# A change to a kernel

A Trainium2 kernel in raw Bass. Each change is traced through the code before it is run; then its result is given, and at the end why.

## The inputs

The reference program's inputs, by name, type and shape:

~~~text
L0_attn_a_x: float32 [1, 2048, 128]
L0_attn_a_Wq: float32 [128, 128]
L0_attn_a_Wk: float32 [128, 128]
L0_attn_a_Wv: float32 [128, 128]
L0_attn_b_Wq: float32 [128, 128]
L0_attn_b_bq: float32 [128]
L0_attn_b_Wk: float32 [128, 128]
L0_attn_b_bk: float32 [128]
L0_attn_b_Wv: float32 [128, 128]
L0_attn_b_bv: float32 [128]
L0_attn_b_Wp: float32 [128, 128]
L0_attn_b_bp: float32 [128]
L0_ffn_Wr: float32 [128, 8]
L0_ffn_br: float32 [8]
L0_ffn_W1: float32 [8, 128, 512]
L0_ffn_b1: float32 [8, 512]
L0_ffn_W2: float32 [8, 512, 128]
L0_ffn_b2: float32 [8, 128]
L1_attn_a_in_proj_w: float32 [512, 128]
L1_attn_a_conv_w: float32 [256, 1, 4]
L1_attn_a_conv_b: float32 [256]
L1_attn_a_x_proj_w: float32 [64, 256]
L1_attn_a_dt_proj_w: float32 [256, 64]
L1_attn_a_dt_proj_b: float32 [256]
L1_attn_a_A_log: float32 [256]
L1_attn_a_D: float32 [256]
L1_attn_a_out_proj_w: float32 [128, 256]
L1_attn_b_W_DQ: float32 [128, 32]
L1_attn_b_b_DQ: float32 [32]
L1_attn_b_W_UQ: float32 [32, 1024]
L1_attn_b_b_UQ: float32 [1024]
L1_attn_b_W_DKV: float32 [128, 32]
L1_attn_b_b_DKV: float32 [32]
L1_attn_b_W_UK: float32 [32, 1024]
L1_attn_b_b_UK: float32 [1024]
L1_attn_b_W_UV: float32 [32, 1024]
L1_attn_b_b_UV: float32 [1024]
L1_attn_b_W_QR: float32 [32, 256]
L1_attn_b_b_QR: float32 [256]
L1_attn_b_W_KR: float32 [128, 32]
L1_attn_b_b_KR: float32 [32]
L1_attn_b_W_O: float32 [1024, 128]
L1_attn_b_b_O: float32 [128]
L1_ffn_kernel: float32 [128, 128]
L1_ffn_bias: float32 [128]
L1_ffn_a: float32 [128, 16]
L1_ffn_b: float32 [16, 128]
L2_attn_a_W_in: float32 [128, 512]
L2_attn_a_conv_w: float32 [256, 1, 3]
L2_attn_a_conv_b: float32 [256]
L2_attn_a_W_B: float32 [256, 16]
L2_attn_a_W_C: float32 [256, 16]
L2_attn_a_A: float32 [16]
L2_attn_a_D: float32 [256]
L2_attn_a_W_out: float32 [256, 128]
L2_attn_b_wq: float32 [16, 128, 8]
L2_attn_b_bq: float32 [16, 1, 8]
L2_attn_b_wk: float32 [16, 128, 8]
L2_attn_b_bk: float32 [16, 1, 8]
L2_attn_b_wv: float32 [16, 128, 8]
L2_attn_b_bv: float32 [16, 1, 8]
L2_attn_b_wo: float32 [128, 128]
L2_attn_b_bo: float32 [128]
L2_ffn_wi: float32 [512, 128]
L2_ffn_bi: float32 [512]
L2_ffn_wo: float32 [128, 512]
L2_ffn_bo: float32 [128]
L2_ffn_lora_A: float32 [8, 16, 128]
L2_ffn_lora_B: float32 [8, 512, 16]
L2_ffn_gate_w: float32 [8, 128]
L2_ffn_gate_b: float32 [8]
L3_attn_a_Wq: float32 [128, 128]
L3_attn_a_Wk: float32 [128, 128]
L3_attn_a_Wv: float32 [128, 128]
L3_attn_a_Wkl: float32 [128, 128]
L3_attn_a_Wvl: float32 [128, 128]
L3_attn_a_haar_Wk: float32 [4, 8, 8]
L3_attn_a_haar_Wv: float32 [4, 8, 8]
L3_attn_a_haar_scale: float32 [4]
L3_attn_a_Wg: float32 [128, 256]
L3_attn_a_bg: float32 [128]
L3_attn_a_Wgo: float32 [1, 128]
L3_attn_a_bgo: float32 [1]
L3_attn_a_Wo: float32 [128, 128]
L3_attn_a_bo: float32 [128]
L3_attn_b_w_qkv: float32 [128, 384]
L3_attn_b_w_out: float32 [128, 128]
L3_attn_b_b_out: float32 [128]
L3_attn_b_mask_logits: float32 [5]
L3_ffn_gate_w: float32 [128, 8]
L3_ffn_gate_b: float32 [8]
L3_ffn_w1: float32 [8, 128, 512]
L3_ffn_b1: float32 [8, 512]
L3_ffn_w2: float32 [8, 512, 128]
L3_ffn_b2: float32 [8, 128]
~~~

## The kernel

This version passes the check below. Parts that the changes do not touch are left out, as marked.

~~~python
from contextlib import ExitStack
import numpy as np
import concourse.bass as bass
from concourse import mybir
F32 = mybir.dt.float32
BF16 = mybir.dt.bfloat16
ACT = mybir.ActivationFunctionType
ALU = mybir.AluOpType
AX = mybir.AxisListType
P = 128
T = 2048
D = 128
NT = T // P
CW = 512
NC = T // CW
TPC = CW // P
EPS = 1e-5
NEG = -1e30
def chunk(c):
    return slice(c * CW, (c + 1) * CW)
def tile(i):
    return slice(i * P, (i + 1) * P)
class Chain:
    def __init__(self, eng, sem, base=0, at=0):
        self.eng, self.sem, self.base, self.n = eng, sem, base, at
# ... lines 26 to 29 left out
class Stage:
# ... lines 31 to 38 left out
    def sem(self, name):
        return self.nc.alloc_semaphore(f"{self.name}_{name}")
    def sb(self, name, shape, dt=F32):
        return self.stack.enter_context(self.nc.sbuf_tensor(f"{self.name}_{name}", shape, dt))
    def ps(self, name, shape, dt=F32):
        return self.stack.enter_context(self.nc.psum_tensor(f"{self.name}_{name}", shape, dt))
def residual_and_norm(g, pairs=None, bias=None, first=False):
    last = g.last
    nc, X, yT, nT, ident = g.nc, g.X, g.yT, g.nT, g.ident
    with Stage(g, "norm") as st:
# ... lines 49 to 56 left out
        xn_ready, fwd_ready, nT_ready, dve_done = (st.sem(n) for n in ("xn_ready", "fwd_ready", "nT_ready", "dve_done"))
# ... lines 58 to 133 left out
def project(g, name, jobs, weights):
    nc = g.nc
    NB = 8
    with Stage(g, name) as st:
        banks = [st.ps(f"bank{i}", [P, CW]) for i in range(NB)]
# ... lines 139 to 179 left out
def first_attention(g):
    nc, nT, yT, W = g.nc, g.nT, g.yT, g.W
    with Stage(g, "running_sum") as st:
        banks = [st.ps(f"v{c}", [P, CW]) for c in range(NC)]
        ones = st.sb("ones", [P, CW])
        prefix = st.sb("prefix", [P, T])
        v_ready, ones_ready, dve_done = st.sem("v_ready"), st.sem("ones_ready"), st.sem("dve_done")
# ... lines 187 to 213 left out
def route(g, weights, Wr, br, mode):
    nc, nT, W = g.nc, g.nT, g.W
    rows = {"gates": 24, "mask": 8, "pair": 19}[mode]
    with Stage(g, "route") as st:
# ... lines 218 to 224 left out
        logits_ready, dve_done, act_in, act_out = (st.sem(n) for n in ("logits_ready", "dve_done", "act_in", "act_out"))
# ... lines 226 to 398 left out
STACKS = 4
PSLOTS = 8
SBANKS = 3
# ... lines 402 to 416 left out
        for half in range((width + 1023) // 1024):
# ... lines 418 to 420 left out
def prepare_heads(g, qT, kT, Vt, Wv, bv, weights):
    nc, nT = g.nc, g.nT
    HALF = T // 2
    with Stage(g, "prepare") as st:
# ... lines 425 to 430 left out
        def half(x, i):
# ... lines 432 to 509 left out
def head_loop(g, Vt, causal):
    nc = g.nc
    groups, S = exp_steps(causal)
    units = max_units(causal)
    U = len(units)
    MAX_LEAD, TURN = MAX_LEADS[causal], TURNS[causal]
    with Stage(g, "heads") as st:
        sps = [st.ps(f"sps{i}", [P, CW]) for i in range(SBANKS)]
        mps = [st.ps(f"mps{i}", [P, 2 * CW]) for i in range(2)]
        ops = st.ps("ops", [P, CW])
# ... lines 520 to 525 left out
        mx = st.sb("mx", [P, NT, 2])
# ... lines 527 to 529 left out
        mT = [st.sb(f"mT{i}", [P, P], BF16) for i in range(2)]
        stack_in = [st.sem(f"stack_in{i}") for i in range(STACKS)]
        m_in = [st.sem(f"m_in{i}") for i in range(STACKS)]
# ... lines 533 to 537 left out
        o_out = [st.sem(f"o_out{i}") for i in range(2)]
# ... lines 539 to 541 left out
        with nc.Block() as block:
# ... lines 543 to 580 left out
            def _(pe):
                def max_unit(u, base, buf):
                    i, half, w, diag = units[u]
# ... lines 584 to 596 left out
                def product(j, h, s):
# ... lines 598 to 601 left out
                    for n, c, off in groups[j]:
                        ins = pe.matmul(ops[32 * c:32 * c + 32, off:CW], vh[s % 2][:, j, :], pslot[n % PSLOTS][:, 0:CW - off],
                                        start=(j == 0), stop=(j == (TPC * c + TPC - 1 if causal else NT - 1)),
                                        tile_position=(0, 32 * c))
                    ins.then_inc(pv_done, 1)
# ... lines 607 to 610 left out
                with pe.Fori(0, HEADS // STACKS) as k:
                    for s in range(STACKS):
                        h = k * STACKS + s
                        nxt = (s + 1) % STACKS
                        pe.wait_ge(m_in[s], k * 48 + 48)
                        pe.wait_ge(stack_in[nxt], k * LOADS + (2 * LOADS if nxt == 0 else LOADS))
                        u = 0
                        for j, group in enumerate(groups):
                            for x, (n, c, off) in enumerate(group):
                                if n >= SBANKS:
                                    pe.wait_ge(ex_done, h * S + (n - (SBANKS - 1)))
# ... lines 622 to 626 left out
                                ins.then_inc(sc_ready, 1)
                                if x == min(1, len(group) - 1) and j >= 1:
                                    product(j - 1, h, s)
                                if u == 0 and due(n):
                                    pe.wait_ge(m_copied, h + 1)
# ... lines 632 to 638 left out
            def _(act):
                act.wait_ge(m_turned, 1)
                act.activation(mT[0][:], tps, ACT.Identity).then_inc(m_copied, 1)
                with act.Fori(0, HEADS // STACKS) as k:
                    for s in range(STACKS):
                        h = k * STACKS + s
                        for j, group in enumerate(groups):
                            for n, c, off in group:
                                act.wait_ge(sc_ready, h * S + (n + 1))
                                if n >= PSLOTS:
                                    old = next(i for i, gr in enumerate(groups) if gr[0][0] <= n - PSLOTS <= gr[-1][0])
                                    act.wait_ge(pv_done, h * NT + (old + 1))
                                act.activation(pslot[n % PSLOTS][:, 0:CW - off], sps[n % SBANKS][:, 0:CW - off], ACT.Exp,
                                               scale=SCALE).then_inc(ex_done, 1)
                                if n == S - TURN + 1:
                                    act.wait_ge(m_turned, h + 2)
                                    act.wait_ge(m_in[s], k * 48 + 48)
                                    act.activation(mT[(s + 1) % 2][:], tps, ACT.Identity).then_inc(m_copied, 1)
            @block.vector
            def _(dve):
                LINKS = 7
                def take_max(u, base):
                    i, half, w, _d = units[u]
                    dve.wait_ge(mx_ready, base + (u + 1))
                    dve.tensor_reduce(mx[:, i, half:half + 1], mps[u % 2][:, 0:w], AX.X, ALU.max).then_inc(mx_taken, 1)
                def split_max(h, base_m, base_d):
                    ch = Chain(dve, dve_done, base=base_d)
                    dve.wait_ge(mx_taken, base_m + U)
# ... lines 667 to 670 left out
                    dve.nop().then_inc(m_split, 1)
                clear_stack(dve, cleared[0], qs[0], ks[0])
                dve.memset(mparts[:], 0.0).then_inc(mx_cleared, 1)
                dve.memset(mx[:], -3e38).then_inc(mx_cleared, 1)
# ... lines 675 to 680 left out
                with dve.Fori(0, HEADS // STACKS) as k:
                    for s in range(STACKS):
                        h = k * STACKS + s
                        dve.wait_ge(sc_ready, h * S + 1)
# ... lines 685 to 688 left out
                        dve.wait_ge(m_turned, h + 1)
                        split_max(h + 1, h * U + U, h * LINKS + LINKS)
                        dve.wait_ge(pv_done, h * NT + NT)
                        dve.wait_ge(osb_free, h + 1)
                        dve.tensor_copy(osb[s % 2][:], ops[:]).then_inc(o_copied, 1)
                        dve.wait_ge(o_copied, h + 1)
# ... lines 695 to 726 left out
def plain_attention(g):
    W, ready = g.W, g.loaded["L2b"]
    with ExitStack() as mem:
        Vt = mem.enter_context(g.nc.sbuf_tensor("L2b_v", [P, NT, D], F32))
# ... lines 731 to 735 left out
        head_loop(g, Vt, causal=False)
# ... lines 737 to 739 left out
def rotary_attention(g):
    nc, W, ready = g.nc, g.W, g.loaded["L0b"]
    with ExitStack() as mem:
        Vt = mem.enter_context(nc.sbuf_tensor("L0b_v", [P, NT, D], F32))
        with ExitStack() as inner:
            qT = inner.enter_context(nc.sbuf_tensor("L0b_qT", [P, T], F32))
            kT = inner.enter_context(nc.sbuf_tensor("L0b_kT", [P, T], F32))
            with Stage(g, "rotary") as st:
# ... lines 748 to 753 left out
                with nc.Block() as block:
# ... lines 755 to 758 left out
                    def rotate(eng, x, sw, done):
                        ch = Chain(eng, done)
                        eng.wait_ge(table_in, 32)
# ... lines 762 to 769 left out
        head_loop(g, Vt, causal=True)
# ... lines 771 to 774 left out
def filtered_attention(g):
    nc, W, ready = g.nc, g.W, g.loaded["L3b"]
    with ExitStack() as mem:
        Vt = mem.enter_context(nc.sbuf_tensor("L3b_v", [P, NT, D], F32))
# ... lines 779 to 805 left out
        head_loop(g, Vt, causal=False)
# ... lines 807 to 907 left out
def clipped_scan(g, e, u_both, states):
    nc = g.nc
    with Stage(g, "clipped") as st:
# ... lines 911 to 915 left out
        dve_done, pool_done, bound_done = st.sem("dve_done"), st.sem("pool_done"), st.sem("bound_done")
        both = u_both[:].rearrange("p i (b t) -> p i b t", t=BLK)
# ... lines 918 to 954 left out
def quantized_linear(g):
    nc, W, ready = g.nc, g.W, g.loaded["L1f"]
    if not g.l1f_made:
        g.l1f_made = True
        with Stage(g, "quantize") as st:
            q, rowmax = st.sb("q", [P, P]), st.sb("rowmax", [P, 1])
            scale, inv, top = st.sb("scale", [P, 1]), st.sb("inv", [P, 1]), st.sb("top", [1, 1])
            ps, ps2, ps3 = st.ps("turned", [1, P]), st.ps("spread", [P, 1]), st.ps("low_rank", [P, P])
            rows_ready, turned, top_ready, spread, done = (st.sem(n) for n in ("rows_ready", "turned", "top_ready", "spread", "done"))
            with nc.Block() as block:
                @block.tensor
                def _(pe):
# ... lines 967 to 971 left out
                    pe.matmul(ps2[:], g.W["ones_row"], top[:], start=True, stop=True).then_inc(spread, 1)
                @block.vector
                def _(dve):
                    ch = Chain(dve, done)
                    dve.wait_ge(ready, 16)
                    dve.tensor_reduce(rowmax[:], W["L1f_kernel"], AX.X, ALU.max, apply_absolute_value=True).then_inc(rows_ready, 1)
                    dve.wait_ge(turned, 1)
                    dve.tensor_reduce(top[:], ps[:], AX.X, ALU.max).then_inc(top_ready, 1)
# ... lines 980 to 1055 left out
def lora_experts(g):
# ... lines 1057 to 1059 left out
    with Stage(g, "lora") as st:
        aps, eps = st.ps("aps", [P, CW]), st.ps("eps", [P, CW])
        hps = [st.ps(f"hps{i}", [P, CW]) for i in range(3)]
        ops = [st.ps(f"ops{i}", [P, CW]) for i in range(2)]
# ... lines 1064 to 1072 left out
        with nc.Block() as block:
# ... lines 1074 to 1106 left out
            def _(act):
                for c in range(NC):
                    act.wait_ge(v_ready, c + 1)
                    act.activation(val[:, chunk(c)], vps[:], ACT.Identity).then_inc(v_copied, 1)
                    act.wait_ge(a_ready, c + 1)
                    act.activation(aT[:, chunk(c)], aps[:], ACT.Identity).then_inc(a_copied, 1)
# ... lines 1113 to 1140 left out
MLA_H, DC, DK = 8, 32, 128
MLA_SCALE = 1.0 / float(np.sqrt(DK + DC))
KC = 2 * DC
def latent_attention(g):
    nc, W, ready, nT = g.nc, g.W, g.loaded["L1b"], g.nT
    with Stage(g, "mla_mem") as mem:
        keys = mem.sb("keys", [P, T])
        Vt = mem.sb("Vt", [P, NT, 64])
        L = mem.sb("L", [DC + 1, MLA_H + 1, KC])
        Bm = mem.sb("Bm", [P, 2, D])
        ybias = mem.sb("ybias", [P, D])
        with Stage(g, "mla_loop_mem") as lm:
            cq = lm.sb("cq", [P, T])
            mrow = [lm.sb(f"mrow{i}", [P, T], BF16) for i in range(2)]
            minus = lm.sb("minus", [P, P], BF16)
            with Stage(g, "mla_clear") as st:
                with nc.Block() as block:
                    @block.vector
                    def _(dve):
                        dve.memset(cq[DC:64, :], 0.0)
                        dve.memset(cq[64:P, :], 0.0)
                    @block.gpsimd
                    def _(pool):
                        for t in mrow:
                            pool.memset(t[:], 0.0)
                        pool.memset(minus[:], -1.0)
            project(g, "latents", [Job(keys, [(W["L1b_Wk2"], nT)], W["L1b_bk2"]),
                                   Job(cq[0:DC + 1, :], [(W["L1b_Wq"], nT)], W["L1b_bq"])], ready)
            with Stage(g, "mla_prep") as st:
                vps = st.ps("vps", [P, NT, DC])
                gps = st.ps("gps", [DC + 1, MLA_H, DC])
# ... lines 1172 to 1174 left out
                with nc.Block() as block:
                    @block.tensor
                    def _(pe):
                        for i in range(NT):
                            ins = pe.matmul(vps[:, i, :], nT[:, tile(i)], W["L1b_Wk"][:, 0:DC], start=True, stop=True)
# ... lines 1180 to 1184 left out
                        for h in range(MLA_H):
                            q = 32 * (h % 4)
                            pe.matmul(bps[h // 4][q:q + 32, :], uv[:, h, :], wo[:, h, :], start=True, stop=True,
                                      tile_position=(0, q))
# ... lines 1189 to 1192 left out
                    def _(dve):
                        ch = Chain(dve, done)
                        ch.link(dve.memset(Vt[:], 0.0))
                        ch.link(dve.memset(Vt[:, :, DC:DC + 1], 1.0))
                        dve.wait_ge(v_ready, 1)
                        dve.tensor_tensor(Vt[:, :, 0:DC], vps[:], W["L1b_bkv"].unsqueeze(1).to_broadcast([P, NT, DC]), ALU.add)
                        dve.wait_ge(g_ready, 1)
                        rope = W["L1b_QR1"].rearrange("p (h j) -> p h j", h=MLA_H)
                        for src, dst, n in ((0, 0, MLA_H), (0, MLA_H, 1)):
                            dve.tensor_copy(L[:, dst:dst + n, 0:DC], gps[:, src:src + n, 0:DC])
                            dve.tensor_copy(L[:, dst:dst + n, DC:2 * DC], rope[:, src:src + n, :])
# ... lines 1204 to 1207 left out
            latent_head_loop(g, cq, keys, mrow, minus, Vt, L)
# ... lines 1209 to 1225 left out
                @block.tensor
                def _(pe):
                    pe.wait_ge(z_in, 32)
                    for i in range(2):
                        for c in range(NC):
                            pe.matmul(zps[i * NC + c][:], W["latent_rows"][:, i * P:(i + 1) * P], zr[:, chunk(c)],
                                      start=True, stop=True).then_inc(spread, 1)
                @block.vector
                def _(dve):
                    dve.wait_ge(z_in, 16)
                    dve.reciprocal(z[:], z[:]).then_inc(inverted, 1)
                    dve.wait_ge(pc_in, 32)
                    for i in range(2):
                        for c in range(NC):
                            dve.wait_ge(spread, i * NC + c + 1)
                            dve.tensor_tensor(pc[i][:, chunk(c)], pc[i][:, chunk(c)], zps[i * NC + c][:], ALU.mult).then_inc(done, 1)
        residual_and_norm(g, [(pc[0], Bm[:, 0, :]), (pc[1], Bm[:, 1, :])], ybias[:])
def latent_head_loop(g, cq, keys, mrow, minus, Vt, L):
    nc = g.nc
    S = NT * 2
# ... lines 1246 to 1253 stand in the diff
        ops = st.ps("ops", [P, CW])
        misc = st.ps("misc", [P, CW])
# ... lines 1256 to 1262 stand in the diff
        mx, m, mrest = st.sb("mx", [P, NT, NC]), st.sb("m", [P, NT]), st.sb("mrest", [P, NT])
# ... lines 1264 to 1286 stand in the diff
                def store(sp, h):
                    sp.wait_ge(o_copied, h + 1)
                    for c in range(NC):
                        q = DC * c
                        sp.dma_start(pc_dram[h * DC:(h + 1) * DC, chunk(c)], osb[0][q:q + DC, :]).then_inc(o_out, 16)
                    sp.wait_ge(z_copied, h + 1)
                    for c in range(NC):
                        q = DC * c
# ... lines 1295 to 1303 stand in the diff
                sp.wait_ge(o_out, 32 * NC * MLA_H)
            @block.gpsimd
            def _(pool):
                for h in range(MLA_H):
# ... lines 1308 to 1324 stand in the diff
                def make_query(h, c):
                    if c == 0:
                        pe.wait_ge(L_ready, 2 * h + 2)
                        if h >= 2:
# ... lines 1329 to 1347 stand in the diff
                    pe.wait_ge(q_copied, NC * h + NC)
# ... lines 1349 to 1355 stand in the diff
                    j = p // 2
                    for x in range(2):
                        half = slice(KC * x, KC * (x + 1))
                        pe.matmul(sps[(n + x) % RING][:], keys[half, tile(j)], qc[h % 2][half, chunk(2 * (p % 2) + x)],
                                  start=True, stop=False)
                    for x in range(2):
                        half = slice(KC * x, KC * (x + 1))
                        pe.matmul(sps[(n + x) % RING][:], minus[half, :], mrow[h % 2][half, chunk(2 * (p % 2) + x)],
                                  start=False, stop=True).then_inc(sc_ready, 1)
                def product(j, h):
                    pe.wait_ge(ex_done, 2 * (S * h + 2 * j + 2))
                    if j == 0 and h:
                        pe.wait_ge(o_copied, h)
                    for c in range(NC):
                        at = (c % 2) * CW
                        ins = pe.matmul(ops[DC * c:DC * (c + 1), :], Vt[:, j, 0:DC],
                                        slot(2 * j + c // 2, h)[:, at:at + CW], start=(j == 0), stop=(j == NT - 1),
# ... lines 1373 to 1391 stand in the diff
                for u in range(U):
                    max_pair(u, 0)
                turn_max(0)
                for h in range(MLA_H):
                    more = h + 1 < MLA_H
                    u = 0
                    for p in range(S):
# ... lines 1399 to 1405 stand in the diff
                        if more and u < due(p):
                            max_pair(u, h + 1)
                            u += 1
                        if p % 2 == 0 and p >= 2:
                            product(p // 2 - 1, h)
                        while more and u < due(p):
                            max_pair(u, h + 1)
                            u += 1
                        if more and p == TURNED:
                            turn_max(h + 1)
                product(NT - 1, MLA_H - 1)
                denominators(MLA_H - 1)
            @block.scalar
# ... lines 1419 to 1429 stand in the diff
                copy_max(0)
                for h in range(MLA_H):
                    more = h + 1 < MLA_H
                    for p in range(S):
                        n = S * h + p
                        for x in range(2):
                            act.wait_ge(sc_ready, 2 * n + x + 1)
                            if x == 0 and n >= SLOTS:
                                old_h, old_p = (n - SLOTS) // S, (n - SLOTS) % S
                                act.wait_ge(pv_done, NT * old_h + old_p // 2 + 1)
                                taken(act, old_p, old_h)
                            act.activation(slot(p, h)[:, x * CW:(x + 1) * CW], sps[(2 * n + x) % RING][:], ACT.Exp,
                                           scale=MLA_SCALE).then_inc(ex_done, 1)
                        if more and FIRST - 1 <= p < FIRST - 1 + NC:
                            take_query(h + 1, p - FIRST + 1)
                        if more and p == TURNED:
                            copy_max(h + 1)
            @block.vector
            def _(dve):
                LINKS = 6
                def take_map(h):
                    for half in range(2):
                        dve.tensor_copy(Lh[0:DC + 1, KC * half:KC * (half + 1)], L[:, h, :]).then_inc(L_ready, 1)
# ... lines 1453 to 1459 stand in the diff
                    ch.link(dve.tensor_reduce(m[:], mx[:], AX.X, ALU.max))
# ... lines 1461 to 1476 stand in the diff
                        dve.wait_ge(o_out, 32 * NC * h)
                    dve.tensor_copy(osb[0][:], ops[:]).then_inc(o_copied, 1)
                def take_denominators(h):
                    dve.wait_ge(z_done, h + 1)
                    dve.tensor_copy(osb[1][:], misc[:]).then_inc(z_copied, 1)
                dve.memset(mparts[:], 0.0).then_inc(dve_cleared, 1)
                dve.memset(Lh[:], 0.0).then_inc(dve_cleared, 1)
                dve.wait_ge(dve_cleared, 2)
                take_map(0)
                for w in range(2 * U):
                    maximum(0, w)
                split_max(0)
                for h in range(MLA_H):
                    more = h + 1 < MLA_H
# ... lines 1491 to 1509 stand in the diff
SLOT = 256
WIDE = P + WINDOW
LEVELS = 4
DEEP = 4
def local_head_loop(g, Vt):
    nc = g.nc
    G = NC
    with Stage(g, "local_heads") as st:
        sps = [st.ps(f"sps{i}", [P, TPC, SLOT]) for i in range(2)]
        mps = st.ps("mps", [P, TPC, SLOT])
        ops = [st.ps(f"ops{i}", [P, CW]) for i in range(2)]
        tps = mps[:, 0, WIDE:SLOT].bitcast(BF16)
        qs = [st.sb(f"qs{i}", [P, T], BF16) for i in range(STACKS)]
        ks = [st.sb(f"ks{i}", [P, T], BF16) for i in range(STACKS)]
        vh = [st.sb(f"vh{i}", [P, NT, 32]) for i in range(2)]
        pslot = [st.sb(f"p{i}", [P, TPC, WIDE]) for i in range(2)]
        osb = [st.sb(f"osb{i}", [P, CW]) for i in range(2)]
        m, mrest = st.sb("m", [P, NT]), st.sb("mrest", [P, NT])
        mparts = st.sb("mparts", [P, P // NT, NT], BF16)
        mT = [st.sb(f"mT{i}", [P, P], BF16) for i in range(2)]
        stack_in = [st.sem(f"stack_in{i}") for i in range(STACKS)]
        m_in = [st.sem(f"m_in{i}") for i in range(STACKS)]
        o_out = [st.sem(f"o_out{i}") for i in range(2)]
        cleared = [st.sem(f"cleared{i}") for i in range(STACKS)]
        (v_cleared, sc_ready, ex_done, pv_done, mx_ready, mx_taken, m_split, m_turned, m_copied, v_ready,
         osb_free, o_copied, dve_done, dve_cleared) = (st.sem(n) for n in (
             "v_cleared", "sc_ready", "ex_done", "pv_done", "mx_ready", "mx_taken", "m_split", "m_turned",
             "m_copied", "v_ready", "osb_free", "o_copied", "dve_done", "dve_cleared"))
        with nc.Block() as block:
            @block.gpsimd
            def _(pool):
# ... lines 1541 to 1543 left out
                with pool.Fori(0, HEADS // 2) as k:
                    for s in range(2):
                        h = k * 2 + s
                        pool.wait_ge(o_copied, h + 1)
                        for c in range(NC):
                            q = 32 * c
                            rows = g.scratch["o"].rearrange("r (g c t) -> r g c t", g=NC, c=TPC)
                            pool.dma_start(rows[bass.ds(h * DH, DH), :, c, :],
                                           osb[s][q:q + DH, :].rearrange("r (g t) -> r g t", g=NC)).then_inc(o_out[s], 16)
                            zrow = g.scratch["z"].rearrange("r (g c t) -> r g c t", g=NC, c=TPC)
                            pool.dma_start(zrow[bass.ds(h, 1), :, c, :],
                                           osb[s][q + DH:q + DH + 1, :].rearrange("r (g t) -> r g t", g=NC)).then_inc(o_out[s], 16)
                        pool.wait_ge(o_out[s], k * (32 * NC) + 32 * NC)
                        pool.nop().then_inc(osb_free, 1)
            @block.sync
            def _(sp):
# ... lines 1560 to 1562 left out
                sp.wait_ge(m_copied, 1)
                put_max(sp, qs[0], mT[0], m_in[0])
                for buf in range(2, STACKS):
                    sp.wait_ge(cleared[buf], CLEARED)
                with sp.Fori(0, HEADS // STACKS) as k:
                    for s in range(STACKS):
                        h = k * STACKS + s
                        sp.wait_ge(sc_ready, h * G + 1)
# ... lines 1571 to 1573 left out
                        sp.wait_ge(m_copied, h + 2)
                        put_max(sp, qs[buf], mT[(s + 1) % 2], m_in[buf])
                sp.wait_ge(stack_in[0], LOADS * 5)
                sp.wait_ge(stack_in[1], LOADS * 5)
                sp.wait_ge(m_in[0], 48 * 5)
            @block.tensor
            def _(pe):
                def max_group(x, need, buf):
                    if need is not None:
                        pe.wait_ge(mx_taken, need)
                    for c in range(TPC):
                        i = TPC * x + c
                        q = qs[buf][0:MROW, tile(i)]
                        if i == 0:
                            pe.matmul(mps[:, c, 0:WIDE], g.ident_bf[:], g.local["mask_first"][:], start=True, stop=False)
                            ins = pe.matmul(mps[:, c, WINDOW:WIDE], q, ks[buf][0:MROW, 0:P], start=False, stop=True)
                        else:
                            pe.matmul(mps[:, c, 0:WIDE], q, ks[buf][0:MROW, P * i - WINDOW:P * (i + 1)], start=True, stop=False)
                            ins = pe.matmul(mps[:, c, 0:WIDE], g.ident_bf[:], g.local["mask_window"][:], start=False, stop=True)
                    ins.then_inc(mx_ready, 1)
                def turn_max(h):
                    pe.wait_ge(m_split, h + 1)
                    pe.transpose(tps, mparts[:].rearrange("p a t -> p (a t)"), g.ident_bf[:]).then_inc(m_turned, 1)
                def scores(x, s):
                    for c in range(TPC):
                        i = TPC * x + c
                        pe.matmul(sps[x % 2][:, c, 0:P], ks[s][0:KROWS, tile(i)], qs[s][0:KROWS, tile(i)], start=True, stop=False)
                        pe.matmul(sps[x % 2][:, c, 0:P], g.ident_bf[:], g.local["mask_own"][:], start=False, stop=True)
                        pe.matmul(sps[x % 2][:, c, P:WIDE], ks[s][0:KROWS, tile(max(i - 1, 0))],
                                  qs[s][0:KROWS, P * i:P * i + WINDOW], start=True, stop=False)
                        mask = g.local["mask_before" if i else "mask_all"]
                        ins = pe.matmul(sps[x % 2][:, c, P:WIDE], g.ident_bf[:], mask[:], start=False, stop=True)
                    ins.then_inc(sc_ready, 1)
                def product(x, s, h):
                    pe.wait_ge(ex_done, h * G + (x + 1))
                    if x == 0:
                        pe.wait_ge(v_ready, h + 1)
                    o = ops[s % 2]
                    for c in range(TPC):
                        pe.matmul(o[32 * c:32 * c + 32, P * x:P * (x + 1)], vh[s % 2][:, TPC * x + c, :],
                                  pslot[x % 2][:, c, 0:P], start=True, stop=False, tile_position=(0, 32 * c))
                    for c in range(TPC):
                        i = TPC * x + c
                        ins = pe.matmul(o[32 * c:32 * c + 32, P * x:P * x + WINDOW], vh[s % 2][:, max(i - 1, 0), :],
                                        pslot[x % 2][:, c, P:WIDE], start=False, stop=True, tile_position=(0, 32 * c))
                    ins.then_inc(pv_done, 1)
# ... lines 1620 to 1623 left out
                with pe.Fori(0, HEADS // STACKS) as k:
                    for s in range(STACKS):
# ... lines 1626 to 1628 left out
                        pe.wait_ge(m_copied, h + 1)
                        max_group(0, h * G + G, nxt)
                        pe.wait_ge(m_in[s], k * 48 + 48)
                        for x in range(G):
                            if x >= 2:
                                pe.wait_ge(ex_done, h * G + (x - 1))
# ... lines 1635 to 1642 left out
            def _(act):
                act.wait_ge(m_turned, 1)
                act.activation(mT[0][:], tps, ACT.Identity).then_inc(m_copied, 1)
                with act.Fori(0, HEADS // STACKS) as k:
                    for s in range(STACKS):
                        h = k * STACKS + s
                        for x in range(G):
                            act.wait_ge(sc_ready, h * G + (x + 1))
                            if x >= 2:
                                act.wait_ge(pv_done, h * G + (x - 1))
                            act.activation(pslot[x % 2][:], sps[x % 2][:, :, 0:WIDE], ACT.Exp, scale=SCALE).then_inc(ex_done, 1)
                        act.wait_ge(m_turned, h + 2)
                        act.wait_ge(m_in[s], k * 48 + 48)
                        act.activation(mT[(s + 1) % 2][:], tps, ACT.Identity).then_inc(m_copied, 1)
            @block.vector
            def _(dve):
                LINKS = 6
                def maxima(h, base_m, base_d):
                    for x in range(G):
                        dve.wait_ge(mx_ready, base_m + (x + 1))
                        dve.tensor_reduce(m[:, TPC * x:TPC * (x + 1)], mps[:, :, 0:WIDE], AX.X, ALU.max).then_inc(mx_taken, 1)
                    dve.wait_ge(mx_taken, base_m + G)
# ... lines 1665 to 1668 left out
                    dve.nop().then_inc(m_split, 1)
                clear_stack(dve, cleared[0], qs[0], ks[0])
                dve.memset(mparts[:], 0.0).then_inc(dve_cleared, 1)
                dve.wait_ge(dve_cleared, 1)
                maxima(0, 0, 0)
                dve.wait_ge(v_cleared, 4)
                with dve.Fori(0, HEADS // STACKS) as k:
                    for s in range(STACKS):
                        h = k * STACKS + s
                        dve.wait_ge(mx_ready, h * G + (G + 1))
                        dve.tensor_scalar(vh[s % 2][:, :, 0:DH], Vt[:, :, bass.ds(h * DH, DH)], 1.0, None,
                                          ALU.mult).then_inc(v_ready, 1)
                        dve.wait_ge(m_turned, h + 1)
                        maxima(h + 1, h * G + G, h * LINKS + LINKS)
                        dve.wait_ge(pv_done, h * G + G)
                        dve.wait_ge(osb_free, h + 1)
                        dve.tensor_copy(osb[s % 2][:], ops[s % 2][:]).then_inc(o_copied, 1)
# ... lines 1686 to 1695 left out
def project_phi(g, name, jobs):
    nc = g.nc
    with Stage(g, name) as st:
        banks = [st.ps(f"bank{i}", [P, CW]) for i in range(8)]
# ... lines 1700 to 1704 left out
        with nc.Block() as block:
            @block.tensor
            def _(pe):
                for n, (c, (_out, lhsT, rhs)) in enumerate(steps):
                    pe.matmul(banks[n][:], lhsT, rhs[:, chunk(c)], start=True, stop=True).then_inc(summed, 1)
# ... lines 1710 to 1720 left out
def level_keys_values(g, k, v, kl, vl, kp, size, bd):
# ... lines 1722 to 1724 left out
    with Stage(g, "level") as st:
        banks = [st.ps(f"bank{i}", [P, CW]) for i in range(2 * NC)]
# ... lines 1727 to 1733 left out
        with nc.Block() as block:
# ... lines 1735 to 1753 left out
            def _(pe):
                for c in range(NC):
                    pe.wait_ge(k_means, c + 1)
                    pe.matmul(banks[c][:], bd[:, 0:P], kl[:, chunk(c)], start=True, stop=True).then_inc(summed, 1)
                for c in range(NC):
                    pe.wait_ge(v_means, c + 1)
                    pe.matmul(banks[NC + c][:], bd[:, P:2 * P], vl[:, chunk(c)], start=True, stop=True).then_inc(summed, 1)
            @block.scalar
            def _(act):
# ... lines 1763 to 1767 left out
                for c in range(NC):
                    act.wait_ge(summed, NC + c + 1)
                    act.activation(kl[:, chunk(c)], banks[NC + c][:], ACT.Identity).then_inc(copied, 1)
# ... lines 1771 to 1867 left out
def hale_attention(g):
    nc, nT, W, ready = g.nc, g.nT, g.W, g.loaded["L3a"]
    with Stage(g, "hale_mem") as mem:
        Vt = mem.sb("Vt", [P, NT, D])
# ... lines 1872 to 1894 left out
        with Stage(g, "hale_global") as st:
# ... lines 1896 to 1901 left out
            fixed_in, dve_done, act_done = st.sem("fixed_in"), st.sem("dve_done"), st.sem("act_done")
            project(g, "global_kv", [Job(k, [(W["L3a_Wk"], nT)]), Job(v, [(W["L3a_Wv"], nT)])], ready)
            project_phi(g, "global_phi", [(qp, W["L3a_Wq"], nT), (kp, W["L3a_Wk"], nT)])
            with nc.Block() as block:
# ... lines 1906 to 1919 left out
                def _(act):
                    act.wait_ge(dve_done, 2)
# ... lines 1922 to 1938 left out
            with Stage(g, "mix") as mx:
                done = mx.sem("done")
# ... lines 1941 to 2062 left out
    before = p > w + (P - WINDOW)
# ... lines 2064 to 2125 left out
def build(nc, x_dram, group_dram, shapes, consts_dram, const_cols, big, out_dram, scratch):
    g = Globals()
    g.nc, g.out_dram, g.big, g.scratch, g.stage_count = nc, out_dram, big, scratch, 0
    with ExitStack() as ctx:
        def sb(name, shape, dt=F32):
            return ctx.enter_context(nc.sbuf_tensor(name, shape, dt))
        g.X, g.nT, g.yT = sb("X", [P, T]), sb("nT", [P, T]), sb("yT", [P, T])
# ... lines 2133 to 2239 left out
~~~

## The check

Each version is built for the chip and then run in the instruction-level simulator with its race detector on. The run must end, and the outputs must be finite and agree with the reference within bounds. A version can fail by a data race, a semaphore race, a deadlock, NaN or inf, wrong values, a read of memory that it has not written, or a refusal by the build. The simulator fills memory that was never written with NaN and refuses most reads of bytes that still belong to an earlier tile.

## Change 1, to the kernel above

~~~diff
--- before.py
+++ after.py
@@ -1246,8 +1246,9 @@
     U = NT * 2
     RING = 3
     SLOTS = 6
-    FIRST, LAST = 4, 28
-    TURNED = 30
+    SUMS = 4
+    FIRST, LAST = SUMS + 2, 25
+    TURNED = 27
     with Stage(g, "latent_heads") as st:
         sps = [st.ps(f"sps{i}", [P, CW]) for i in range(RING)]
         mps = [st.ps(f"mps{i}", [P, CW]) for i in range(RING)]
@@ -1256,7 +1257,6 @@
         tps = misc[:, 0:P // 2].bitcast(BF16)
         qc = [st.sb(f"qc{i}", [P, T]) for i in range(2)]
         psum = st.sb("psum", [P, 2, 2 * CW])
-        psum_dve = st.sb("psum_dve", [P, 2 * CW])
         Lh = st.sb("Lh", [P, P])
         pslot = [st.sb(f"p{i}", [P, 2 * CW]) for i in range(SLOTS)]
         osb = [st.sb(f"osb{i}", [P, CW]) for i in range(2)]
@@ -1264,23 +1264,23 @@
         mparts = st.sb("mparts", [P, P // NT, NT], BF16)
         mT = [st.sb(f"mT{i}", [P, P], BF16) for i in range(2)]
         m_in = [st.sem(f"m_in{i}") for i in range(2)]
-        (L_ready, q_ready, q_copied, sc_ready, ex_done, pv_done, added_even, added_odd, added_dve, z_done, mx_ready, mx_taken,
-         m_split, m_turned, m_copied, o_copied, z_copied, o_out, dve_done, dve_cleared) = (st.sem(n) for n in (
-             "L_ready", "q_ready", "q_copied", "sc_ready", "ex_done", "pv_done", "added_even", "added_odd", "added_dve", "z_done",
+        (L_ready, q_ready, q_copied, sc_ready, ex_done, pv_done, added_even, added_odd, z_done, mx_ready, mx_taken, m_split,
+         m_turned, m_copied, o_copied, z_copied, o_out, dve_done, dve_cleared) = (st.sem(n) for n in (
+             "L_ready", "q_ready", "q_copied", "sc_ready", "ex_done", "pv_done", "added_even", "added_odd", "z_done",
              "mx_ready", "mx_taken", "m_split", "m_turned", "m_copied", "o_copied", "z_copied", "o_out", "dve_done", "dve_cleared"))
         pc_dram, z_dram = g.scratch["pc"], g.scratch["z"]
-        EVEN, ODD, DVE_ADDS = S // 2 - 1, S // 4 - 1, S // 4 - 1
+        ADDS = S // 2 - 1
+        MAPS = 32
         def due(p):
             return max(0, min(U, -(-(p - FIRST + 1) * U // (LAST - FIRST + 1))))
         def slot(p, h):
             return pslot[(S * h + p) % SLOTS]
         def taken(eng, p, h):
-            if p % 2 == 0:
-                eng.wait_ge(added_even, EVEN * h + max(1, p // 2))
-            elif p % 4 == 1:
-                eng.wait_ge(added_odd, ODD * h + max(1, p // 4))
-            else:
-                eng.wait_ge(added_dve, DVE_ADDS * h + max(1, p // 4))
+            eng.wait_ge(added_odd if p % 2 else added_even, ADDS * h + max(1, p // 2))
+        def query_bank(h, c):
+            return ops if h == 0 and c % 2 else misc
+        def max_bank(h, w):
+            return (mps + sps)[w % (2 * RING)] if h == 0 else mps[(2 * U * h + w) % RING]
         with nc.Block() as block:
             @block.sync
             def _(sp):
@@ -1295,9 +1295,8 @@
                         sp.dma_start(z_dram[h:h + 1, chunk(c)], osb[1][q:q + 1, :]).then_inc(o_out, 16)
                 for h in range(MLA_H):
                     sp.wait_ge(m_copied, h + 1)
-                    for r in range(3):
-                        for top in (0, KC):
-                            sp.dma_start(mrow[h % 2][top + r:top + r + 1, :], mT[h % 2][NT * r:NT * (r + 1), :]).then_inc(m_in[h % 2], 16)
+                    for top in (0, KC):
+                        sp.dma_start(mrow[h % 2][top:top + 3, :], mT[h % 2][0:3 * NT, :]).then_inc(m_in[h % 2], 16)
                     if h:
                         store(sp, h - 1)
                 store(sp, MLA_H - 1)
@@ -1308,17 +1307,16 @@
                     for p in range(2, S):
                         if p == 2 and h:
                             pool.wait_ge(z_done, h)
+                        pool.wait_ge(ex_done, 2 * (S * h + p) + 2)
                         if p % 2 == 0:
-                            pool.wait_ge(ex_done, 2 * (S * h + p) + 2)
                             so_far = slot(0, h)[:] if p == 2 else psum[:, 0, :]
                             if p > 2:
-                                pool.wait_ge(added_even, EVEN * h + p // 2 - 1)
+                                pool.wait_ge(added_even, ADDS * h + p // 2 - 1)
                             pool.tensor_tensor(psum[:, 0, :], so_far, slot(p, h)[:], ALU.add).then_inc(added_even, 1)
-                        elif p % 4 == 1:
-                            pool.wait_ge(ex_done, 2 * (S * h + p) + 2)
-                            so_far = slot(1, h)[:] if p == 5 else psum[:, 1, :]
-                            if p > 5:
-                                pool.wait_ge(added_odd, ODD * h + p // 4 - 1)
+                        else:
+                            so_far = slot(1, h)[:] if p == 3 else psum[:, 1, :]
+                            if p > 3:
+                                pool.wait_ge(added_odd, ADDS * h + p // 2 - 1)
                             pool.tensor_tensor(psum[:, 1, :], so_far, slot(p, h)[:], ALU.add).then_inc(added_odd, 1)
             @block.tensor
             def _(pe):
@@ -1329,19 +1327,20 @@
                             pe.wait_ge(z_copied, h - 1)
                         if h:
                             pe.wait_ge(m_copied, h)
-                    else:
-                        pe.wait_ge(q_copied, NC * h + c)
-                    pe.matmul(misc[:], Lh[:], cq[:, chunk(c)], start=True, stop=True).then_inc(q_ready, 1)
+                    if h or c >= 2:
+                        pe.wait_ge(q_copied, NC * h + c - (0 if h else 1))
+                    pe.matmul(query_bank(h, c)[:], Lh[:], cq[:, chunk(c)], start=True, stop=True).then_inc(q_ready, 1)
                 def max_pair(u, h):
                     i = u // 2
                     if u % 8 == 0:
                         pe.wait_ge(q_copied, NC * h + u // 8 + 1)
+                    banks = RING if h else 2 * RING
                     w = 2 * (U * h + u)
-                    if w + 1 >= RING:
-                        pe.wait_ge(mx_taken, w + 2 - RING)
+                    if w + 1 >= banks:
+                        pe.wait_ge(mx_taken, w + 2 - banks)
                     for x in range(2):
                         half = slice(KC * x, KC * (x + 1))
-                        pe.matmul(mps[(w + x) % RING][:], qc[h % 2][half, tile(i)], keys[half, chunk(2 * (u % 2) + x)],
+                        pe.matmul(max_bank(h, 2 * u + x)[:], qc[h % 2][half, tile(i)], keys[half, chunk(2 * (u % 2) + x)],
                                   start=True, stop=True).then_inc(mx_ready, 1)
                 def turn_max(h):
                     pe.wait_ge(m_split, h + 1)
@@ -1349,7 +1348,9 @@
                     pe.transpose(tps, mparts[:].rearrange("p a t -> p (a t)"), g.ident_bf[:]).then_inc(m_turned, 1)
                 def scores(p, h):
                     if p == 0:
-                        pe.wait_ge(m_in[h % 2], 96 * (h // 2 + 1))
+                        pe.wait_ge(m_in[h % 2], MAPS * (h // 2 + 1))
+                        if h == 0:
+                            pe.wait_ge(mx_taken, 2 * U)
                     n = 2 * (S * h + p)
                     if n + 1 >= RING:
                         pe.wait_ge(ex_done, n + 2 - RING)
@@ -1373,19 +1374,16 @@
                                         tile_position=(0, DC * c))
                     ins.then_inc(pv_done, 1)
                 def denominators(h):
-                    pe.wait_ge(added_even, EVEN * (h + 1))
-                    pe.wait_ge(added_odd, ODD * (h + 1))
-                    pe.wait_ge(added_dve, DVE_ADDS * (h + 1))
+                    pe.wait_ge(added_even, ADDS * (h + 1))
+                    pe.wait_ge(added_odd, ADDS * (h + 1))
+                    if h:
+                        pe.wait_ge(z_copied, h)
                     if h + 1 < MLA_H:
                         pe.wait_ge(m_copied, h + 2)
                     for c in range(NC):
                         ins = pe.matmul(misc[DC * c:DC * (c + 1), :], Vt[:, 0, DC:2 * DC],
                                         psum[:, c // 2, (c % 2) * CW:(c % 2 + 1) * CW],
-                                        start=True, stop=(c < 2), tile_position=(0, DC * c))
-                    for c in (2, 3):
-                        ins = pe.matmul(misc[DC * c:DC * (c + 1), :], Vt[:, 0, DC:2 * DC],
-                                        psum_dve[:, (c % 2) * CW:(c % 2 + 1) * CW],
-                                        start=False, stop=True, tile_position=(0, DC * c))
+                                        start=True, stop=True, tile_position=(0, DC * c))
                     ins.then_inc(z_done, 1)
                 for c in range(NC):
                     make_query(0, c)
@@ -1399,7 +1397,7 @@
                         scores(p, h)
                         if p == 0 and h:
                             product(NT - 1, h - 1)
-                        if p == 2 and h:
+                        if p == SUMS and h:
                             denominators(h - 1)
                         if more and FIRST - 1 <= p < FIRST - 1 + NC:
                             make_query(h + 1, p - FIRST + 1)
@@ -1419,11 +1417,11 @@
             def _(act):
                 def take_query(h, c):
                     act.wait_ge(q_ready, NC * h + c + 1)
-                    act.activation(qc[h % 2][:, chunk(c)], misc[:], ACT.Identity).then_inc(q_copied, 1)
+                    act.activation(qc[h % 2][:, chunk(c)], query_bank(h, c)[:], ACT.Identity).then_inc(q_copied, 1)
                 def copy_max(h):
                     act.wait_ge(m_turned, h + 1)
                     if h >= 2:
-                        act.wait_ge(m_in[h % 2], 96 * (h // 2))
+                        act.wait_ge(m_in[h % 2], MAPS * (h // 2))
                     act.activation(mT[h % 2][:], tps, ACT.Identity).then_inc(m_copied, 1)
                 for c in range(NC):
                     take_query(0, c)
@@ -1453,7 +1451,7 @@
                 def maximum(h, w):
                     n = 2 * U * h + w
                     dve.wait_ge(mx_ready, n + 1)
-                    dve.tensor_reduce(mx[:, w // NC, w % NC:w % NC + 1], mps[n % RING][:], AX.X, ALU.max).then_inc(mx_taken, 1)
+                    dve.tensor_reduce(mx[:, w // NC, w % NC:w % NC + 1], max_bank(h, w)[:], AX.X, ALU.max).then_inc(mx_taken, 1)
                 def split_max(h):
                     dve.wait_ge(mx_taken, 2 * U * (h + 1))
                     ch = Chain(dve, dve_done, base=LINKS * h)
@@ -1461,16 +1459,6 @@
                     split3(ch, dve, [mparts[:, a, :] for a in range(3)], m[:], mrest[:])
                     assert ch.n == LINKS
                     dve.nop().then_inc(m_split, 1)
-                def add(p, h):
-                    dve.wait_ge(ex_done, 2 * (S * h + p) + 2)
-                    if p == 7:
-                        if h:
-                            dve.wait_ge(z_done, h)
-                        so_far = slot(3, h)[:]
-                    else:
-                        dve.wait_ge(added_dve, DVE_ADDS * h + p // 4 - 1)
-                        so_far = psum_dve[:]
-                    dve.tensor_tensor(psum_dve[:], so_far, slot(p, h)[:], ALU.add).then_inc(added_dve, 1)
                 def take_product(h):
                     dve.wait_ge(pv_done, NT * (h + 1))
                     if h:
@@ -1491,19 +1479,16 @@
                     for p in range(S):
                         if p == 1 and h:
                             take_product(h - 1)
-                        if p == 2 and h:
-                            take_denominators(h - 1)
                         if more and p == 2:
                             dve.wait_ge(m_turned, h + 1)
                             take_map(h + 1)
-                        if p % 4 == 1 and p >= 9:
-                            add(p - 2, h)
+                        if p == SUMS and h:
+                            take_denominators(h - 1)
                         if more:
                             for w in range(2 * due(p - 1), 2 * due(p)):
                                 maximum(h + 1, w)
                             if p == LAST:
                                 split_max(h + 1)
-                    add(S - 1, h)
                 take_product(MLA_H - 1)
                 take_denominators(MLA_H - 1)
 WINDOW = 64
~~~

### Trace

1. Hunks in order.
- Constants: SUMS=4, FIRST=6, LAST=25, TURNED=27. They place steps in the loop over p.
- `psum_dve` and `added_dve` go. 19 names meet 19 strings.
- ADDS = 32//2-1 = 15, MAPS = 32, and a new `taken`, `query_bank` and `max_bank`.
- SP: two DMAs of three rows replace six of one row, on `m_in`.
- Pool: every odd p is now added too, into `psum[:, 1, :]`.
- PE: `make_query`, `max_pair`, `scores` and `denominators` get new waits and banks. `denominators` moves from p=2 to p=4.
- ACT: `take_query` and `copy_max` use the new bank and count.
- DVE: `maximum` uses `max_bank`, `add` is gone, and `take_denominators` moves to p=4.

2. Do the first queries share banks safely? For h=0, c=0 goes to misc and c=1 to ops with no wait, since c=1 is the first use of ops here and `Lh` was already awaited through `L_ready`. c=2 reuses misc and waits `NC*h + c - 1` = 1, the copy of c=0. c=3 reuses ops and waits 2, the copy of c=1. PE writes one bank while ACT reads the other, so the two engines stay off one bank. The first later writer of ops is `product(0, 0)`. Before it, `max_pair(24, 0)` waits `q_copied` 0+3+1 = 4, so the ops copy of c=3 is over. For h=1, c=0 waits 4, c=1 waits 5, c=3 waits 7: each previous copy is complete.

3. Are six banks enough for head 0 maxima? For u=0,1,2, w=0,2,4 and w+1 is at most 5, so there is no wait and banks 0..5 are fresh. For u=3, w=6: the wait is `mx_taken` 8-6 = 2, which frees w=0 and 1. For u=31, w=62: the wait is 58, so tiles 0..57 are taken, and the old occupants are 56 and 57. DVE reads `max_bank(0, w)`, index w%6, as PE writes with 2u+x. Three of these banks are sps, and `scores(0, 0)` has no `ex_done` wait at n=0. The added `pe.wait_ge(mx_taken, 2 * U)`, 64, covers that.

4. Does the ring change safely at head 1? w=64 goes to mps[64%3] = mps[1]. Everything of head 0 was taken by the wait of 64. For u=1, w=66: the wait is 65, so tile 64 (mps[1]) is taken. PE writes mps[0] and mps[1]; 65, in mps[2], may still be read. That agrees with RING=3. DVE computes the same index (64*h+w)%3.

5. Is the DMA of three rows correct and legal? The destination is [3, 2048] and the source [48, 128], both 6144 bf16 elements. Each side steps partitions in dim 0 only, so the warning of the Trainium skill's page "DMA: Bandwidth & Descriptors" about later dims stepping partitions is not met by these slices as written. Row-major order sends source rows 0..15 to row top, 16..31 to top+1 and 32..47 to top+2, as the old r loop did. The old pair, [1, 2048] against [16, 128], had unequal shapes as well, but not several rows on both sides. How the builder matches the new pair is not printed. That leaves a small open risk, not a fault shown by the lines.

6. Counts on `m_in`: each head adds 2*16 = 32 to its parity. `scores(0, h)` waits 32*(h//2+1): h=0 gives 32, h=2 gives 64, h=7 gives 128. `copy_max(2)` waits 32, so mT[0]'s earlier DMAs have landed before it is overwritten. Both DMAs of a head are counted before the next on that parity is issued, because that issue needs `m_copied`, which follows `copy_max`. Could row h+2 overwrite mrow in use? SP waits `m_copied` h+3, which comes at p=27 of head h+1, after all scores of head h.

7. Pool sums. Even p=2,4,..,30 make 15 increments, odd p=3,..,31 make 15. p=2 adds slot 0 and slot 2. p=3 adds slot 1 and slot 3. p=4 waits `added_even` 15h+1, p=5 waits `added_odd` 15h+1, and p=31 waits 15h+14. `ex_done` at 2*(S*h+p)+2 covers both halves of slot p, and so all earlier ones. The first writes to psum in head h follow `z_done` h, after the matmuls that read psum. Operands are SBUF f32, legal for GpSimd.

8. Is a slot freed only after its read? ACT at p=6 needs `taken(0)`: `added_even` 15h+1, the p=2 add that reads slot 0. p=7 needs `added_odd` 15h+1, the p=3 add that reads slot 1. p=8 needs slot 2, again even count 1. p=9 needs slot 3, odd count 1. In the next head, p=5 needs old p=31, odd count 15. Each also waits the matching `pv_done`. All agree.

9. Does the sum cover the right chunks? `product` takes chunks 0,1 from even slots and 2,3 from odd. `denominators` reads `psum[:, c // 2, ...]`, so c=2,3 read the odd sum, which now has all sixteen terms (p=1 through the first add). The removed matmuls carried the p%4==3 share; nothing is lost or doubled. Each c owns a quadrant, and all have start and stop set, so no group is left open.

10. The new life of misc. In head h: p=4 `denominators(h-1)`, p=5..8 queries of h+1, p=27 `turn_max(h+1)`. At p=4 PE waits `m_copied` h+1, so the turned maxima were read. At p=5, for h>=1, `make_query(h+1, 0)` waits `z_copied` h, the copy of the p=4 result. `turn_max` waits `q_copied` for all four queries, as printed. At the tail, `denominators(7)` has no `m_copied` wait, but `denominators(6)` waited 8, and the new `z_copied` 7 orders it after DVE's read. Without `make_query` in head 7, that line is the one that closes it.

11. Deadlock at p=4 to 6? PE at p=4 needs `added_even` and `added_odd` 15h, from Pool's previous head, whose last inputs are the exps of p=31, already demanded by `product(15, h-1)` at p=0. Pool then waits `z_done` h at its p=2. ACT may run p=0..5 before it needs Pool: those old slots are p=26..31 of head h-1. So `scores(4)`, which needs `ex_done` up to half of p=3, is met, PE issues the denominators, and Pool goes on before ACT needs it at p=6. There is no cycle.

12. DVE order in head h: p=1 `take_product(h-1)`, p=2 `take_map(h+1)` on `m_turned` h+1 (done at p=27 before), p=4 `take_denominators(h-1)` on `z_done` h. PE's p=2 product needs `o_copied` h from DVE p=1, which needs only `pv_done` 16h from PE p=0. PE's p=5 query needs `L_ready` and `z_copied`, both from DVE by p=4. SP's `store(h-1)` waits those same copies, and `take_product(h)` waits `o_out` 128h, which needs `z_copied` h, met at p=4 of head h. osb[1] is rewritten after that wait too.

13. `due`: due(5)=0, due(6)=ceil(32/20)=2, due(10)=8, due(24)=31, due(25)=32. At p=6 PE waits `q_copied` 4(h+1)+1; ACT copies that query after the exps of p=5, which need no later PE work. u=8 is first met at p=11, long after query 1 at p=6. DVE walks the same intervals and splits at p=25, mparts having been released by `m_turned` h+1. PE turns and ACT copies at p=27, after both have passed `scores(27)`.

14. Left names: no EVEN, ODD, DVE_ADDS or `add` remains in printed lines. SBUF shrinks by 4 KiB per partition and PSUM stays at 8 banks.

15. Weighing: banks, slot counts and the order of all engines agree. The riskiest new access is the use of sps for head 0 maxima, closed by `pe.wait_ge(mx_taken, 2 * U)`. The only residue is the builder's handling of the [3, 2048] from [48, 128] DMA. The forecast is a pass.

Verdict before the run: it passes the check (chance of passing: 86 in 100).

### Result

The version passed the check. It also gave the right result on a Trainium2 chip.

## Why change 1 passed

A near version failed with a data race:

~~~text
PsumBankConflict: PSUM bank conflict (core 0): PE WRITE(31_latent_heads_misc) and the earlier DVE READ(31_latent_heads_misc) both use PSUM bank 7, partitions 0-31, and nothing orders them: the earlier instruction is DVE instruction #2355 and engine PE is only synchronized with DVE instructions through #2354.
Prior Instruction I-14728 : DVE TensorCopy wait:S[31_latent_heads_z_done]>=7 out=[dt.float32@31_latent_heads_osb1_set:[[512, 128], [1, 512]]] in=[dt.float32@31_latent_heads_misc_set:[[512, 128], [1, 512]]]  update:S[31_latent_heads_z_copied]++1
[cut]
~~~

From that version to this one:

~~~diff
--- before.py
+++ after.py
@@ -1377,4 +1377,6 @@
                     pe.wait_ge(added_even, ADDS * (h + 1))
                     pe.wait_ge(added_odd, ADDS * (h + 1))
+                    if h:
+                        pe.wait_ge(z_copied, h)
                     if h + 1 < MLA_H:
                         pe.wait_ge(m_copied, h + 2)
~~~

The weak place is the last write of `misc`. Change 1 removes `psum_dve` and with it `pe.wait_ge(added_dve, DVE_ADDS * (h + 1))`. In the passing kernel that wait also kept PE behind DVE: the last `add` of a head stands after `take_denominators(h - 1)` on DVE, so its increment implied that the earlier copy out of `misc` was over.

For h=1 to 6 another wait remains. `make_query(h + 1, 0)` waits `z_copied` h before PE issues `denominators(h)`. Head 7 makes no query for a next head, turns no maxima and skips the `m_copied` wait. The last DVE result PE waits for there is `o_copied` 7, at `product(0, 7)`; DVE reads `misc` for denominators 6 after that.

The near version lacks `if h:` / `pe.wait_ge(z_copied, h)`. Its message shows that read, `z_done>=7` with update `z_copied`, against a PE write of `misc`, with PE synchronized only through #2354 while the read is #2355. The PE instruction is not printed; it is likely the first matmul of `denominators(7)`. The added line makes it wait for `z_copied` 7.

The rule is in the message, and the PSUM page agrees: two engines must not access one bank and quadrant at once.

The trace in hindsight. The forecast was right. Step 10 decided it: it found that head 7 has no `make_query` and that `z_copied` 7 orders `denominators(7)` after the DVE read. It did not say that the removed `added_dve` wait had given this order before, and step 15 named the `sps` reuse as the riskiest access instead.

Step 12 is false in "which needs only pv_done 16h": for h of 2 or more `take_product(h - 1)` also waits `o_out` 128(h-1), which is met by the stores of earlier heads.

Step 5 left open how the builder pairs three rows with 48 source rows; the pass and the right result on the chip settle that for these shapes.

To carry over. When work moves off an engine and its semaphore wait goes, list what else that wait ordered, such as an earlier read of a shared PSUM bank by the same engine. Check the last trip separately, where the waits inside `if more` are absent.
